# A change to a kernel

A Trainium2 kernel in raw Bass. Each change is traced through the code before it is run; then its result is given, and at the end why.

## The inputs

From the reference program:

~~~python
kernel_name = 'mk_recurrent_d1_jaxref_r4_b4a310'
~~~

The reference program's inputs, by name, type and shape:

~~~text
L0_attn_x: float32 [8, 512, 512]
L0_attn_Wq: float32 [512, 512]
L0_attn_Wk: float32 [512, 512]
L0_attn_Wv: float32 [512, 512]
L0_attn_Wo: float32 [512, 512]
L0_ffn_w_fc: float32 [2048, 512]
L0_ffn_w_proj: float32 [512, 2048]
~~~

## The kernel

This version passes the check below. Parts that the changes do not touch are left out, as marked.

~~~python
import itertools
from contextlib import ExitStack
import concourse.bass as bass
from concourse import mybir
F32 = mybir.dt.float32
F16 = mybir.dt.float16
BF16 = mybir.dt.bfloat16
ALU = mybir.AluOpType
ACT = mybir.ActivationFunctionType
AX_X = mybir.AxisListType.X
P = 128
NB, S, D = 8, 512, 512
H, DK = 16, 32
NF = DK // 2
F = 4 * D
NT = S // P
ND = D // P
FC = F // P
HS = P // NF
GH = P // DK
NG = H // GH
KS = 3 * DK
SPLITS = 3
# ... lines 24 to 30 left out
PROBS = 1280
ROUNDS = [(i, h, 1) for i in (3, 2) for h in range(H)]
ROUNDS += [r for h in range(0, H, 4) for r in ((0, h, 4), (1, h, 2), (1, h + 2, 2))]
NR = len(ROUNDS)
SHORT = [r for r in range(NR) if ROUNDS[r][0] == 0]
LONG = [r for r in range(NR) if ROUNDS[r][0] > 0]
# ... lines 37 to 50 stand in the diff
LN_EARLY = 6
IN_BANK_1 = LONG.index(max(r for r in range(NR) if S_BANKS[r % NSB] == 1)) + 1
# ... lines 53 to 77 stand in the diff
            return ctx.enter_context(nc.sbuf_tensor(name, shape, dt))
        def sem(name):
            return ctx.enter_context(nc.semaphore(name))
# ... lines 81 to 87 stand in the diff
        probs = arena[:]
        arena_f = arena[:].rearrange("p a b c -> p (a b c)")
        hid = arena_f[:, 0:8192].bitcast(F16).rearrange("p (s f t) -> p s f t", s=2, f=FC)
        rope_prods = arena_f[:, 8192:10240].rearrange("p (k t) -> p k t", k=4)
        result = rope_prods
        xr_buf = sb("xr_buf", [P, NT, D], F32)
# ... lines 94 to 99 left out
        mix = sb("mix", [P, 2, S], F32)
# ... lines 101 to 111 left out
        split_buf = sb("split_buf", [P, 2, 4, S], F16)
        split_f = split_buf[:].rearrange("p a b t -> p (a b t)").bitcast(F32)
        squares = [xh_buf[:, k, :] for k in SQ_SLOTS]
        ctx_f32 = split_f[:, 0:1024].rearrange("p (a t) -> p a t", a=2)
        inv_spread = split_f[:, 1024:1536]
        invT = split_f[0:SPLITS * H, 1536:1536 + S // 2].bitcast(F16)
# ... lines 118 to 124 stand in the diff
        ident32 = sb("ident32", [P, P], F32)
        mask_q = sb("mask_q", [P, P], BF16)
        selector = sb("selector", [SPLITS * H, H, DK], F16)
        ones32 = sb("ones32", [P, 1], F32)
        ones16 = sb("ones16", [P, P], F16)
        mean_var = sb("mean_var", [P, NT, 2], F32)
# ... lines 131 to 151 stand in the diff
        tab_dma, ones_dma = sem("tab_dma"), sem("ones_dma")
        consts = sem("consts")
        w_max_ready, w_max_all = sem("w_max_ready"), sem("w_max_all")
        w_abs_part, w_abs_dve, w_abs_ready, w_abs_all = sem("w_abs_part"), sem("w_abs_dve"), sem("w_abs_ready"), sem("w_abs_all")
        attn_scl_step, ffn_scl_step = sem("attn_scl_step"), sem("ffn_scl_step")
# ... lines 157 to 159 left out
        rowsum_ps, rowsum_kept = sem("rowsum_ps"), sem("rowsum_kept")
# ... lines 161 to 172 left out
        wo_ps, scaled_ready, result_ready = sem("wo_ps"), sem("scaled_ready"), sem("result_ready")
# ... lines 174 to 176 left out
        down_ps, down_kept = sem("down_ps"), sem("down_kept")
# ... lines 178 to 181 left out
        invT_ps, invT_ready = sem("invT_ps"), sem("invT_ready")
        selector_step = sem("selector_step")
        maxT_ps, maxT_ready = sem("maxT_ps"), sem("maxT_ready")
        sums_read, ffn_step, var_ready, rstd_ready = sem("sums_read"), sem("ffn_step"), sem("var_ready"), sem("rstd_ready")
        ln_ready = sem("ln_ready")
        centred, tanh_ready, gate_ready = sem("centred"), sem("tanh_ready"), sem("gate_ready")
        st_ps, probs_ready, probs_masked, pv_ps = sem("st_ps"), sem("probs_ready"), sem("probs_masked"), sem("pv_ps")
        spread_ps, spread_kept, ctx_ready = sem("spread_ps"), sem("spread_kept"), sem("ctx_ready")
        ctx_hi, ctx_lo = sem("ctx_hi"), sem("ctx_lo")
        S_Q, S_K, S_V, S_O, INV, EXP_SCALE, SVO = 0, 1, 2, 3, 4, 8, 9
        G_FC, G_PROJ, INV_G, DIV, INV_DIV, BIT_EPS_G, HALF_GP, MINUS_LIFT = 10, 11, 12, 13, 15, 17, 18, 19
# ... lines 193 to 210 left out
        KEPT_IN_UP = {0: fu[5:7], 1: fu[7:8], 2: fu[8:10], 3: fu[10:11], 4: fu[11:12], 6: fu[12:13], 7: fu[13:14], 8: fu[14:15], 9: fu[15:16]}
        OUT_TURNS_AFTER_QK = [[], ou[0:1], ou[1:2], ou[2:3], ou[3:4], [], [], []]
# ... lines 213 to 219 stand in the diff
        def ring(u):
            return rings[u >= n_first][:, u % 4]
        def rounded_unit(u):
            return rounded[u // 2 % 2][:, u % 2, :]
# ... lines 224 to 229 left out
        def _(sp):
            def load_weight(raw, w, n):
                sp.dma_start(raw, w.rearrange("(c p) d -> p c d", p=P)).then_inc(w_dma[n], 16)
# ... lines 233 to 259 left out
            def body(b, first=False, last=False):
# ... lines 261 to 266 left out
                for pair in range(4):
# ... lines 268 to 276 left out
                    order = ((0, 0, 1), (0, 1, 0))[pair // 2]
# ... lines 278 to 282 left out
                def load_next():
                    sp.dma_start(x_sb, x[b + 1].rearrange("(t p) d -> p t d", p=P)).then_inc(x_dma, 16)
# ... lines 285 to 288 left out
                sp.wait_ge(maxT_ready, b + 1)
                sp.dma_start(q_stack[KS:KM, :, :], maxT[:, :]).then_inc(max_dma, 16)
# ... lines 291 to 296 left out
            body(0, first=True)
# ... lines 298 to 304 stand in the diff
                    sp.wait_ge(result_ready, (NB - 1) * NT + 1)
                else:
                    sp.wait_ge(last_ready, t)
                sp.dma_start(out[NB - 1].rearrange("(t p) d -> t p d", p=P)[t], result[:, t, :]).then_inc(out_dma, 16)
            sp.wait_ge(out_dma, NB * NT * 16)
        @block.tensor
        def _(pe):
            pe.wait_ge(consts, 1)
            def turn_weights(first, end):
                for u in range(first, end):
# ... lines 315 to 319 left out
                    for k in range(8 if n_first <= u < n_first + n_tern else 0):
                        mm = pe.transpose(banks[:, turn_bank(u) + k // 4, (k % 4) * P:(k % 4 + 1) * P],
                                          rounded_unit(u)[:, k * P:(k + 1) * P], ident32[:])
                    for k in range(8 if u < n_first or u >= n_first + n_tern else 0):
                        mm = pe.transpose(banks16[:, turn_bank(u), k * P:(k + 1) * P],
                                          ring(u)[:, k // 4, (k % 4) * P:(k % 4 + 1) * P], ident16[:])
                    mm.then_inc(w_turned, 1)
            def spread_largest(k, m, bank):
                pe.wait_ge(w_max_ready, k + 1)
                pe.matmul(banks[:, bank, 0:P], w_all[:, m:m + 1].broadcast_to([P, P]), ident32[:], start=True, stop=True).then_inc(w_max_all, 1)
            def add_magnitudes(m):
                pe.wait_ge(w_abs_ready, m + 1)
                pe.matmul(banks[:, 5 * m, 0:1], ones32[:].broadcast_to([P, P]), w_all[:, 4 + m:5 + m], start=True, stop=True
                          ).then_inc(w_abs_all, 1)
# ... lines 334 to 340 stand in the diff
                    for k, (a, r) in enumerate(((0, 0), (0, 1), (1, 0))):
                        lhs, rhs = hi_lo(a, r, c)
                        mm = pe.matmul(out_ap, lhs, rhs, start=(c == 0 and k == 0), stop=(c == n - 1 and k == 2))
                return mm
            def out_projection(b):
# ... lines 346 to 352 stand in the diff
                for t in range(OUT_EARLY, NT):
# ... lines 354 to 360 stand in the diff
                            yield
            def turn_tokens(b, t, first=False):
                if t == 0 and not first:
                    pe.wait_ge(probs_ready, b * H - 1)
                if t == 3 and not first:
                    pe.wait_ge(probs_ready, b * H)
                pe.wait_ge(xhat_ready, b * NT + t + 1)
                for c in range(ND):
                    mm = pe.transpose(banks[:, X_BANKS[t], c * P:(c + 1) * P], xhat[:, t, c * P:(c + 1) * P], ident32[:])
                mm.then_inc(xT_ps, 1)
            def last_out_products(b, t, groups):
                for c in groups:
                    for k, (a, r) in enumerate(((0, 0), (0, 1), (1, 0))):
                        mm = pe.matmul(banks[:, LAST_BANKS[t], :], ctxT[:, a, c, t * P:(t + 1) * P], voT[:, 1, r, c, :],
                                       start=(c == 0 and k == 0), stop=(c == NG - 1 and k == 2))
                return mm
            def last_out_projection(b):
                pe.wait_ge(ctx_lo, b * NG + NG - 1)
                for t in range(NT):
                    last_out_products(b, t, range(1 if t < NT - 1 else 0, NG - 1))
                pe.wait_ge(ctx_lo, b * NG + NG)
                for t in range(NT):
                    last_out_products(b, t, range(NG - 1, NG)).then_inc(wo_ps, 1)
            def body(b, first=False, last=False):
                for t in range(NT):
# ... lines 386 to 393 stand in the diff
                                   lambda a, r, c: (xT[:, a, c, t * P:(t + 1) * P], voT[:, 0, r, c, :]),
                                   ND, "v").then_inc(v_ps, 1)
# ... lines 396 to 401 left out
                for pair in range(4):
                    if pair >= 2:
                        pe.wait_ge(rope_prod_ready, b * 16 + 4 * (pair - 2) + 4)
                    if first:
                        pe.wait_ge(w_kept, ND + 2 * pair + 2)
# ... lines 407 to 443 left out
                for f in range(FC):
# ... lines 445 to 448 left out
                    else:
                        pe.wait_ge(sq_ready, b * FC + f - NUB + 1)
                    if first:
                        pe.wait_ge(w_kept, n_first + max(f // 2 + 1, 4))
                    for c in range(ND):
                        for part in range(2):
                            mm = pe.matmul(banks[:, UP_BANKS[f % NUB], :], fcT[:, c, f * P:(f + 1) * P], xT[:, part, c, :],
                                           start=(c == 0 and part == 0), stop=(c == ND - 1 and part == 1))
                    mm.then_inc(fc_ps, 1)
                    for u in TURNS_IN_UP.get(f, []) if first else []:
# ... lines 459 to 488 stand in the diff
                    ternary_row_sums()
                downs = itertools.chain(() if first else late_out_projection(b - 1), down())
                ahead = 0 if first else OUT_BESIDE_SCORES
# ... lines 492 to 498 stand in the diff
                        given += 1
# ... lines 500 to 504 left out
                for i in range(NT):
                    mm = pe.transpose(banks16[0:SPLITS * H, 1, i * P:(i + 1) * P],
                                      max_parts[:, i].rearrange("p s h -> p (s h)"), ident16[:])
# ... lines 508 to 518 stand in the diff
                    given += 1
                pe.wait_ge(sum_ready, b * len(LONG) + len(LONG))
                pe.wait_ge(short_summed, b * len(SHORT) + len(SHORT))
                def scores(h):
                    if h == 0 and first:
                        pe.wait_ge(ones_dma, 16 * SPLITS)
# ... lines 525 to 534 stand in the diff
                                       start=True, stop=True)
# ... lines 536 to 554 stand in the diff
                    if j == 2:
                        pe.wait_ge(probs_masked, 2 * (b * H + GH * (g + 1)))
                    if j == 0:
                        if g == 0:
# ... lines 559 to 564 stand in the diff
                        mm = pe.matmul(banks[k * DK:(k + 1) * DK, 6, j * P:S], v_sb[:, j, head * DK:(head + 1) * DK],
                                       probs[:, g % 2, k, at:at + n], start=(j == 0), stop=(j == NT - 1),
                                       tile_position=(0, k * DK))
                    if j == NT - 1:
                        mm.then_inc(pv_ps, 1)
                for g in range(NG + 1):
                    for k in range(GH):
                        if g < NG:
                            scores(GH * g + k)
                        for _ in range(DOWN_PER_HEAD if g == 0 else 0):
# ... lines 575 to 582 stand in the diff
                            pe.wait_ge(probs_ready, b * H + H - 1)
                            pe.wait_ge(ctx_lo, b * NG + 1)
                            for t in range(NT - 1):
                                last_out_products(b, t, range(1))
                        if g == NG and not last:
# ... lines 588 to 594 left out
            spread_largest(0, 2, 1)
            turn_weights(0, 2)
            for t in range(2):
                turn_tokens(0, t, first=True)
# ... lines 599 to 605 stand in the diff
            body(NB - 1, last=True)
            last_out_projection(NB - 1)
        @block.scalar
        def _(act):
            def keep_weights(u):
# ... lines 611 to 614 left out
                if unit[0] == "fc":
                    dst = fcT[:, :, unit[1] * P:(unit[1] + 2) * P].rearrange("p c (o n) -> p o c n", o=2)
                    mm = nc.scalar.activation(dst, lifted.rearrange("p (o c n) -> p o c n", o=2, c=ND), ACT.Sign, bias=col(MINUS_LIFT))
                elif unit[0] == "proj":
                    _, o, f = unit
                    mm = nc.scalar.activation(projT[:, 4 * f:4 * f + 8, o * P:(o + 1) * P], lifted.rearrange("p (f n) -> p f n", f=8),
                                              ACT.Sign, bias=col(MINUS_LIFT))
                else:
                    _, m, o = unit
                    src = banks16[:, turn_bank(u), :].rearrange("p (s c n) -> p s c n", s=2, c=ND)
                    if m >= 2:
                        mm = nc.scalar.copy(voT[:, m - 2, :, :, o * P:(o + 1) * P], src)
                    for part, half in [(p, h) for p in range(2) for h in range(2)] if m < 2 else []:
                        part_src = src[:, part].rearrange("p c (h f two) -> p c f h two", h=GH, two=2)[:, :, :, :, half]
                        dst = qkT[:, m, part, :, o // 2, half, :].rearrange("p c (f h) -> p c f h", h=HS)
                        mm = nc.scalar.copy(dst[:, :, :, GH * (o % 2):GH * (o % 2) + GH], part_src)
# ... lines 631 to 657 left out
            def body(b, first=False, last=False):
# ... lines 659 to 687 left out
                def square(f):
                    act.wait_ge(hid_lo_ready, b * FC + f + 1)
                    if b == 1 and f == 0:
                        act.wait_ge(w_unit_ready, n_units)
                    if f > NSQ:
                        act.wait_ge(sq_added, b * (FC - 1) + f - NSQ)
                    dst = sq_sum[:] if f == 0 else squares[f % NSQ]
                    nc.scalar.activation(dst, banks[:, UP_BANKS[f % NUB], :], ACT.Square, scale=col(INV_G)).then_inc(sq_ready, 1)
                for f in range(FC):
                    act.wait_ge(fc_ps, b * FC + f + 1)
                    up = banks[:, UP_BANKS[f % NUB], :]
                    nc.scalar.activation(up, up, ACT.Gelu, scale=col(G_FC)).then_inc(gelu_ready, 1)
                    for u in KEPT_IN_UP.get(f, []) if first else []:
                        keep_weights(u)
                    if f == 0:
                        split_rotated(3)
                    if f >= 1:
                        square(f - 1)
                nc.scalar.preload_act_table(ACT.Exp)
# ... lines 707 to 713 stand in the diff
                        act.wait_ge(shifted, b * len(SHORT) + SHORT.index(r) + 1)
                        block = banks[:, S_BANKS[r % NSB], 0:n * keys]
                        nc.scalar.activation(block, block, ACT.Exp, scale=col(EXP_SCALE)).then_inc(short_exp, 1)
                    else:
                        if r < BIAS_DVE:
                            act.wait_ge(exp_bias_dve, b * BIAS_DVE + r + 1)
                        else:
                            act.wait_ge(exp_bias_ready, b * (len(LONG) - BIAS_DVE) + LONG.index(r) - BIAS_DVE + 1)
                        for k in range(n):
                            block = banks[:, S_BANKS[r % NSB], k * keys:(k + 1) * keys]
                            mm = nc.scalar.activation(block, block, ACT.Exp, scale=col(EXP_SCALE),
                                                      bias=exp_bias[:, i, h0 + k:h0 + k + 1],
# ... lines 726 to 735 stand in the diff
                for h in range(H):
                    g = h // GH
                    act.wait_ge(st_ps, b * H + h + 1)
                    if h % GH == 0 and g == 1 and not first:
# ... lines 740 to 749 stand in the diff
                                         scale=gate_scale[:, 0, t:t + 1]).then_inc(tanh_ready, 1)
                split_context(3)
            body(0, first=True)
            for b in range(1, NB - 1):
# ... lines 754 to 756 left out
        def _(dve):
# ... lines 758 to 761 left out
            def attn_step(k, ins):
                ins.then_inc(attn_scl_step, 1)
# ... lines 764 to 798 left out
            def scale_of(k, m, bank, floor):
                at = 3 * k + (k == 3)
                dve.wait_ge(w_max_all, k + 1)
                attn_step(at + 1, nc.vector.tensor_reduce(col(m), banks[:, bank, 0:P], AX_X, ALU.max))
                attn_step(at + 2, nc.vector.tensor_scalar(col(m), col(m), floor, None, ALU.max))
                attn_step(at + 3, nc.vector.reciprocal(col(INV + m), col(m)))
            def out_weights():
# ... lines 806 to 808 left out
                nc.vector.tensor_scalar(gate_scale[:, 1, :], gate_scale[:, 0, :], col(SVO), None, ALU.mult).then_inc(ffn_step, 1)
# ... lines 810 to 812 left out
            def absolute_sum(k):
                width = F * D // P // N_ABS
                nc.vector.tensor_reduce(w_part[:, k:k + 1], raw_fc.rearrange("p c d -> p (c d)")[:, k * width:(k + 1) * width],
                                        AX_X, ALU.add, apply_absolute_value=True).then_inc(w_abs_dve, 1)
            def first_weights():
# ... lines 818 to 820 left out
                scale_of(0, 2, 1, 1e-30)
                for u in range(ND):
# ... lines 823 to 829 stand in the diff
                split_tokens(0, (3,))
                for u in range(ND + 2, 2 * ND):
                    split_weights(u)
                largest(1)
                scale_of(2, 1, 5, 1e-12)
# ... lines 835 to 870 left out
            def scale_by_gate(b, sums, tiles, final=False):
                dve.wait_ge(rope_sum_ready, sums)
                if final:
# ... lines 874 to 880 stand in the diff
                        dve.wait_ge(scaled_ready, b * NT + t + 1)
                        nc.vector.tensor_tensor(result[:, t, :], result[:, t, :], xhat[:, t, :], ALU.add).then_inc(last_ready, 1)
            def normalise(b):
                dve.wait_ge(ln_ready, b + 1)
                for t in range(NT):
                    nc.vector.tensor_scalar(xhat[:, t, :], x_sb[:, t, :], ln[:, 6, t:t + 1], ln[:, 7, t:t + 1],
                                            ALU.mult, ALU.add).then_inc(xhat_ready, 1)
# ... lines 888 to 897 left out
            def body(b, first=False, last=False):
# ... lines 899 to 970 left out
                nc.vector.tensor_copy(maxT[:, :], banks16[0:SPLITS * H, 1, 0:S]).then_inc(maxT_ready, 1)
                mean, ex2 = ffn[:, 0, :], ffn[:, 1, :]
# ... lines 973 to 981 stand in the diff
                    dve.wait_ge(ffn_step, b * n_step + k)
                step(1, nc.vector.tensor_tensor(msq, mean, mean, ALU.mult))
# ... lines 984 to 989 stand in the diff
                step(6, nc.vector.scalar_tensor_tensor(gate_scale[:, 0, :], rstd, col(HALF_GP), nan_if_0, ALU.mult, ALU.mult))
                if not first:
                    step(7, nc.vector.tensor_scalar(gate_scale[:, 1, :], gate_scale[:, 0, :], col(SVO), None, ALU.mult))
                dve.wait_ge(sum_ready, b * len(LONG) + len(LONG))
                dve.wait_ge(short_summed, b * len(SHORT) + len(SHORT))
                dve.wait_ge(max_split, b + 1)
# ... lines 996 to 1012 stand in the diff
                    if g >= 1:
                        dve.wait_ge(ctx_ready, b * NG + g)
                    dve.wait_ge(spread_ps, b * NG + g + 1)
                    nc.vector.tensor_copy(inv_spread, banks[:, 7, :]).then_inc(spread_kept, 1)
# ... lines 1017 to 1025 stand in the diff
                                                   ALU.add, ALU.mult).then_inc(gate_ready, 1)
                for g in range(NG):
# ... lines 1028 to 1040 left out
            scale_by_gate(NB - 1, NB * 8, range(NT), final=True)
        @block.gpsimd
        def _(pool):
            nc.gpsimd.memset(ones32[:], 1.0)
            nc.gpsimd.memset(ones16[:], 1.0)
# ... lines 1046 to 1051 stand in the diff
            for ident in (ident16, ident32):
                nc.gpsimd.affine_select(ident[:], ident[:], [[-1, P]], ALU.not_equal, 1.0, base=0, channel_multiplier=1)
            for part in range(SPLITS):
                if part:
                    pool.wait_ge(selector_step, part)
                nc.gpsimd.affine_select(selector[:], selector[:], [[-1, H], [0, DK]], ALU.not_equal, 1.0 / INV_GROW,
                                        base=-H * part, channel_multiplier=1).then_inc(selector_step, 1)
# ... lines 1059 to 1092 left out
            def add_x(b, t):
                pool.wait_ge(resid_dma[t % 2], b * 32 + 16 * (t // 2) + 16)
                pool.wait_ge(scaled_ready, b * NT + t + 1)
                nc.gpsimd.tensor_tensor(result[:, t, :], result[:, t, :], resid[:, t % 2, :], ALU.add).then_inc(result_ready, 1)
            def add_half_of_x(b, t, half):
                cols = slice(half * D // 2, (half + 1) * D // 2)
                pool.wait_ge(resid_dma[t % 2], b * 32 + 16 * (t // 2) + 16)
                pool.wait_ge(scaled_ready, b * NT + t + 1)
# ... lines 1101 to 1103 left out
            def body(b, first=False, last=False):
                for pair in range(4):
                    for half in range(2):
                        pool.wait_ge(rot_hi_ready, b * 8 + 2 * pair + half + 1)
                        nc.gpsimd.tensor_tensor(split_buf[:, pair % 2, 2 + half, :], rope_sum[:, pair % 2, half, :],
                                                split_buf[:, pair % 2, half, :], ALU.subtract).then_inc(rot_lo_ready, 1)
                if not first:
                    for t in range(2):
                        add_x(b - 1, t)
                for f in range(1, FC):
                    pool.wait_ge(sq_ready, b * FC + f + 1)
                    if f >= 2:
                        pool.wait_ge(sq_added, b * (FC - 1) + f - 1)
                    nc.gpsimd.tensor_tensor(sq_sum[:], sq_sum[:], squares[f % NSQ], ALU.add).then_inc(sq_added, 1)
# ... lines 1118 to 1139 left out
                def split_context(g):
                    pool.wait_ge(ctx_hi, b * NG + g + 1)
                    nc.gpsimd.tensor_tensor(ctxT[:, 1, g, :], ctx_f32[:, g % 2, :], ctxT[:, 0, g, :], ALU.subtract).then_inc(ctx_lo, 1)
# ... lines 1143 to 1181 left out
~~~

## The check

Each version is built for the chip and then run in the instruction-level simulator with its race detector on. The run must end, and the outputs must be finite and agree with the reference within bounds. A version can fail by a data race, a semaphore race, a deadlock, NaN or inf, wrong values, a read of memory that it has not written, or a refusal by the build. The simulator fills memory that was never written with NaN and refuses most reads of bytes that still belong to an earlier tile.

## Change 1, to the kernel above

~~~diff
--- before.py
+++ after.py
@@ -37,14 +37,14 @@
 SUM_LAG = 2
 UP_BANKS = (1, 0, 2)
 NUB = len(UP_BANKS)
-S_BANKS = (3, 4, 5, 2, 1)
+S_BANKS = (3, 4, 0, 2, 1)
 NSB = len(S_BANKS)
 UP_END = {UP_BANKS[f % NUB]: f + 1 for f in range(FC)}
 EARLY = 3
 SQ_SLOTS = (0, 1, 3)
 NSQ = len(SQ_SLOTS)
 OUT_MATMULS = 3 * D // P
-OUT_EARLY = 2
+OUT_EARLY = 1
 OUT_BESIDE_SCORES = (NT - OUT_EARLY) * OUT_MATMULS
 BIAS_DVE = 4
 LN_STEPS = 9
@@ -53,25 +53,28 @@
 N_ABS = 8
 ABS_ACT = 3
 DOWN_MATMULS = 2 * FC
+DOWN_BANKS = (7, 5, 6)
+N_HALF = 2 * (NT - 1)
+DW = D + 2
 DOWN_BESIDE_SCORES = (NT - 1) * DOWN_MATMULS
 EXP_COLS = [sum(n * ((i + 1) * P + 412) if i else 940 for i, _, n in ROUNDS[:r + 1]) for r in range(NR)]
-FIRST_LEAD = (0, 0, 11, 13, 16)
-LEAD = (0, 0, 11, 17, 20)
+FIRST_LEAD = (0, 2, 11, 13, 16)
+LEAD = (0, 4, 11, 17, 20)
 def given_after_rounds(lead, total):
     return [lead[r] if r < NSB else lead[-1] + (total - lead[-1]) * EXP_COLS[r - NSB] // EXP_COLS[-1] for r in range(NR)]
 def round_behind(given, matmuls):
     return 1 + min(r for r in range(NR) if given[r] >= matmuls)
 FIRST_GIVEN = given_after_rounds(FIRST_LEAD, DOWN_BESIDE_SCORES)
 GIVEN = given_after_rounds(LEAD, OUT_BESIDE_SCORES + DOWN_BESIDE_SCORES)
-FIRST_KEEP_DOWN = tuple(round_behind(FIRST_GIVEN, (t + 1) * DOWN_MATMULS) for t in range(2))
-KEEP_DOWN = tuple(round_behind(GIVEN, OUT_BESIDE_SCORES + (t + 1) * DOWN_MATMULS) for t in range(2))
+FIRST_KEEP_DOWN = tuple(round_behind(FIRST_GIVEN, (h + 1) * DOWN_MATMULS // 2) for h in range(4))
+KEEP_DOWN = tuple(round_behind(GIVEN, OUT_BESIDE_SCORES + (h + 1) * DOWN_MATMULS // 2) for h in range(4))
 SCALED_AFTER = {round_behind(GIVEN, (t + 1 - OUT_EARLY) * OUT_MATMULS): t for t in range(OUT_EARLY, NT)}
 RESIDUAL_AFTER = {r + 2 + half: (t, half) for r, t in SCALED_AFTER.items() for half in range(2)}
 DOWN_BESIDE_EXP = 12
-LAST_BANKS = (3, 4, 5, 0)
+LAST_BANKS = (0, 1, 2, 3)
 DOWN_PER_HEAD = 4
 DOWN_BEFORE_MAXIMA = DOWN_BESIDE_SCORES + 8
-X_BANKS = (3, 4, 5, 2)
+X_BANKS = (0, 1, 2, 3)
 def program(nc, x, w_q, w_k, w_v, w_o, w_fc, w_proj, rope_cos, rope_sin, out, norm_row):
     with ExitStack() as ctx:
         def sb(name, shape, dt):
@@ -81,7 +84,8 @@
         qkT = sb("qkT", [P, 2, 2, ND, 2, 2, P], F16)
         voT = sb("voT", [P, 2, 2, ND, D], F16)
         fcT = sb("fcT", [P, ND, F], F16)
-        projT = sb("projT", [P, FC, D], F16)
+        proj_ones = sb("proj_ones", [P, FC, DW], F16)
+        projT = proj_ones[:, :, 1:D + 1]
         stacks = sb("stacks", [P, 2, H, S], F16)
         q_stack, k_stack = stacks[:, 0], stacks[:, 1]
         arena = sb("arena", [P, 2, GH, PROBS], F32)
@@ -118,7 +122,9 @@
         sq_sum = xh_buf[:, 2, :]
         v_sb = sb("v_sb", [P, NT, D], F32)
         ctxT = sb("ctxT", [P, 2, NG, S], F16)
-        gate = sb("gate", [P, NT, D], F32)
+        gate_sum = sb("gate_sum", [P, NT, D + 1], F32)
+        gate = gate_sum[:, :, 1:D + 1]
+        gate_f = gate_sum[:].rearrange("p t c -> p (t c)")
         resid = sb("resid", [P, 2, D], F32)
         w_rowsum = sb("w_rowsum", [P, D], F16)
         ident16 = sb("ident16", [P, P], F16)
@@ -131,21 +137,22 @@
         ln = sb("ln", [P, 8, NT], F32)
         norm_c = sb("norm_c", [P, NT], F32)
         minus_half = sb("minus_half", [P, NT], F32)
-        ffn = sb("ffn", [P, 12, NT], F32)
+        ffn = mix[:, 1, 256:256 + 12 * NT].rearrange("p (k t) -> p k t", k=12)
         gate_scale = sb("gate_scale", [P, 2, NT], F32)
-        w_part = ffn[:].rearrange("p k t -> p (k t)")[:, 0:2 * N_ABS]
+        w_part = ln[:].rearrange("p k t -> p (k t)")[:, 0:2 * N_ABS]
         w_all = sb("w_all", [P, 6], F32)
         scl = sb("scl", [P, 20], F32)
-        raw_attn = [gate[:], ctxT[:].rearrange("p a b t -> p (a b t)").bitcast(F32).rearrange("p (a t) -> p a t", a=ND),
+        raw_attn = [gate_f[:, 0:ND * D].rearrange("p (c d) -> p c d", c=ND), ctxT[:].rearrange("p a b t -> p (a b t)").bitcast(F32).rearrange("p (a t) -> p a t", a=ND),
                     v_sb[:], xhat]
         raw_fc = stacks[:].rearrange("p a h t -> p (a h t)").bitcast(F32).rearrange("p (c d) -> p c d", c=FC)
         raw_proj = arena_f[:, 0:8192].rearrange("p (c d) -> p c d", c=ND)
         rings = [split_buf[:].rearrange("p a (b s) t -> p (a b) s t", s=2),
                  arena_f[:, 0:2048].bitcast(F16).rearrange("p (b s t) -> p b s t", b=4, s=2)]
-        rounded = [gate[:].rearrange("p (s a) t -> p s (a t)", s=2),
+        rounded = [gate_f[:, 0:NT * D].rearrange("p (s c) -> p s c", s=2),
                    ctxT[:].rearrange("p a b t -> p (a b t)").bitcast(F32).rearrange("p (s c) -> p s c", s=2)]
         magnitudes = resid[:].rearrange("p a t -> p (a t)")
         banks = ctx.enter_context(nc.psum_tensor("banks", [P, 8, 512], F32))
+        banks_f = banks[:].rearrange("p b c -> p (b c)")
         banks16 = banks[:].rearrange("p b c -> p (b c)").bitcast(F16).rearrange("p (b c) -> p b c", b=8)
         st_region = [banks[:, 0:3, :].rearrange("p b c -> p (b c)"), banks[:, 3:6, :].rearrange("p b c -> p (b c)")]
         w_dma = [sem(f"w_dma{i}") for i in range(6)]
@@ -213,7 +220,7 @@
         OUT_KEPT_BEFORE_ROPE = [ou[0:1], ou[1:3], ou[3:4], []]
         def turn_bank(u):
             if u < 3:
-                return (6, 7, 0)[u]
+                return (6, 7, 5)[u]
             if n_first <= u < n_first + n_tern:
                 return 6 if u % 2 == n_first % 2 else 0 if u < n_first + 4 else 3
             return 6 + (u + 1) % 2
@@ -298,7 +305,7 @@
             for b in range(1, NB - 1):
                 body(b)
             body(NB - 1, last=True)
-            sp.wait_ge(sums_read, NB)
+            sp.wait_ge(sums_read, 2 * NB)
             sp.dma_start(xhat, x[NB - 1].rearrange("(t p) d -> p t d", p=P)).then_inc(last_x_dma, 16)
             for t in range(NT):
                 if t == 0:
@@ -334,7 +341,7 @@
             def ternary_row_sums():
                 pe.wait_ge(w_kept, n_first + n_tern)
                 for f in range(FC):
-                    mm = pe.matmul(banks[:, 7, :], ones16[:], projT[:, f, :], start=(f == 0), stop=(f == FC - 1))
+                    mm = pe.matmul(banks[:, 6, :], ones16[:], projT[:, f, :], start=(f == 0), stop=(f == FC - 1))
                 mm.then_inc(rowsum_ps, 1)
             def three_products(out_ap, hi_lo, n, key):
                 for c in range(n):
@@ -346,7 +353,7 @@
                 for t in range(OUT_EARLY):
                     if t == 0:
                         pe.wait_ge(ctx_lo, b * NG + NG)
-                    three_products(banks[:, 6 + t % 2, :],
+                    three_products(banks[:, 7 - t % 2, :],
                                    lambda a, r, c: (ctxT[:, a, c, t * P:(t + 1) * P], voT[:, 1, r, c, :]),
                                    NG, "o").then_inc(wo_ps, 1)
             def late_out_projection(b):
@@ -354,7 +361,7 @@
                     pe.wait_ge(scaled_ready, b * NT + t - 1)
                     for c in range(NG):
                         for k, (a, r) in enumerate(((0, 0), (0, 1), (1, 0))):
-                            mm = pe.matmul(banks[:, 6 + t % 2, :], ctxT[:, a, c, t * P:(t + 1) * P], voT[:, 1, r, c, :],
+                            mm = pe.matmul(banks[:, 7 - t % 2, :], ctxT[:, a, c, t * P:(t + 1) * P], voT[:, 1, r, c, :],
                                            start=(c == 0 and k == 0), stop=(c == NG - 1 and k == 2))
                             if c == NG - 1 and k == 2:
                                 mm.then_inc(wo_ps, 1)
@@ -386,8 +393,6 @@
                     pe.wait_ge(xlo_ready, b * NT + t + 1)
                     if t == 0 and first:
                         pe.wait_ge(w_kept, ND)
-                    if t == 1 and first:
-                        pe.wait_ge(attn_scl_step, 4)
                     if t >= 2:
                         pe.wait_ge(v_ready, b * NT + t - 1)
                     three_products(banks[:, t % 2, :],
@@ -459,30 +464,40 @@
                         turn_weights(u, u + 1)
                     if first and f == 0:
                         add_magnitudes(1)
-                    if f >= FC - EARLY:
+                    if FC - EARLY <= f < FC - 1:
                         score_round(f - (FC - EARLY))
                 def down():
-                    for t in range(NT):
-                        if t < 2 and not first:
-                            pe.wait_ge(scaled_ready, b * NT - 1 + t)
-                        if t == 0:
+                    for h in range(N_HALF):
+                        t, low = h // 2, h % 2
+                        cols = slice(low * (D // 2 + 1), D // 2 + 1 + low * D // 2)
+                        if t == NT - 2:
+                            cols = slice(1 + low * D // 2, (D // 2 + 1) + low * (D // 2 + 1))
+                        if h == 0:
                             pe.wait_ge(sq_ready, b * FC + FC - 2)
-                        if t == 1 and first:
+                        if h == 0 and not first:
+                            pe.wait_ge(scaled_ready, b * NT - 1)
+                        if h == 2 and not first:
+                            pe.wait_ge(scaled_ready, b * NT)
+                        if h == 2 and first:
                             pe.wait_ge(rowsum_kept, 1)
-                        if t >= 2:
-                            pe.wait_ge(down_kept, b * 2 + t - 1)
-                        order = [(f, part) for f in range(FC) for part in range(2)]
-                        if t == NT - 1:
-                            order = [(f, part) for part in range(2) for f in range(FC)]
-                        for f, part in order:
-                            if t == 0 and part == 0:
+                        if h >= 3:
+                            pe.wait_ge(down_kept, b * 4 + h - 2)
+                        for f in range(FC):
+                            if h == 0:
                                 pe.wait_ge(hid_lo_ready, b * FC + f + 1)
-                            lhs = hid[:, part, f, t * P:(t + 1) * P]
-                            ends = dict(start=(f == 0 and part == 0), stop=(f == FC - 1 and part == 1))
-                            if t < NT - 1:
-                                pe.matmul(banks[:, 0, t:t + 1], lhs, ones16[:, 0:1], **ends)
-                            mm = pe.matmul(banks[:, 6 + t % 2, :], lhs, projT[:, f, :], **ends)
-                            if ends["stop"]:
+                            for part in range(2):
+                                mm = pe.matmul(banks[:, DOWN_BANKS[h % 3], 0:cols.stop - cols.start],
+                                               hid[:, part, f, t * P:(t + 1) * P], proj_ones[:, f, cols],
+                                               start=(f == 0 and part == 0), stop=(f == FC - 1 and part == 1))
+                            if f == FC - 1:
+                                mm.then_inc(down_ps, 1)
+                            yield
+                    pe.wait_ge(down_kept, b * 4 + 4)
+                    for part in range(2):
+                        for f in range(FC):
+                            mm = pe.matmul(banks[:, 7, :], hid[:, part, f, S - P:S], projT[:, f, :],
+                                           start=(f == 0 and part == 0), stop=(f == FC - 1 and part == 1))
+                            if f == FC - 1 and part == 1:
                                 mm.then_inc(down_ps, 1)
                             yield
                 if first:
@@ -492,7 +507,7 @@
                 given_after = FIRST_GIVEN if first else GIVEN
                 given = 0
                 for r in range(NR):
-                    if r >= EARLY:
+                    if r >= EARLY - 1:
                         score_round(r)
                     while given < given_after[r]:
                         next(downs)
@@ -508,11 +523,11 @@
                 mm.then_inc(maxT_ps, 1)
                 for f in range(FC):
                     for part in range(2):
-                        pe.matmul(banks[:, 0, NT - 1:NT], hid[:, part, f, S - P:S], ones16[:, 0:1],
+                        pe.matmul(banks[:, 6, D // 2 + 1:D // 2 + 2], hid[:, part, f, S - P:S], ones16[:, 0:1],
                                   start=(f == 0 and part == 0), stop=(f == FC - 1 and part == 1))
                 pe.wait_ge(sq_added, b * (FC - 1) + FC - 1)
                 for t in range(NT):
-                    mm = pe.matmul(banks[:, 0, NT + t:NT + t + 1], sq_sum[:, t * P:(t + 1) * P], ones32[:], start=True, stop=True)
+                    mm = pe.matmul(banks[:, 6, D // 2 + 2 + t:D // 2 + 3 + t], sq_sum[:, t * P:(t + 1) * P], ones32[:], start=True, stop=True)
                 mm.then_inc(sq_ps, 1)
                 while given < ahead + NT * DOWN_MATMULS - DOWN_BESIDE_EXP:
                     next(downs)
@@ -525,10 +540,10 @@
                     if h == 0:
                         pe.wait_ge(max_dma, (b + 1) * 16)
                     if h == 1:
-                        pe.wait_ge(sums_read, b + 1)
+                        pe.wait_ge(centred, b * NT + 1)
                     if h >= 2:
                         pe.wait_ge(probs_ready, b * H + h - 1)
-                    ps = st_region[(h + 1) % 2]
+                    ps = st_region[h % 2]
                     for j in (0, 1, 3, 2):
                         at, n = KEY_COLS[j], S - j * P
                         mm = pe.matmul(ps[:, at:at + n], k_stack[0:KM, h, j * P:(j + 1) * P], q_stack[0:KM, h, j * P:S],
@@ -536,19 +551,11 @@
                     mm.then_inc(st_ps, 1)
                 def turn_inverses():
                     pe.wait_ge(inv_split, b + 1)
-                    pe.wait_ge(centred, b * NT + NT - 1)
+                    pe.wait_ge(centred, b * NT + 1)
                     for i in range(NT):
                         mm = pe.transpose(banks16[0:SPLITS * H, 6, i * P:(i + 1) * P],
                                           inv_parts[:, i].rearrange("p s h -> p (s h)"), ident16[:])
                     mm.then_inc(invT_ps, 1)
-                def spread_inverses(g):
-                    if g == 0:
-                        pe.wait_ge(invT_ready, b + 1)
-                        pe.wait_ge(centred, b * NT + NT)
-                    else:
-                        pe.wait_ge(spread_kept, b * NG + g)
-                    pe.matmul(banks[:, 7, :], selector[:, GH * g:GH * (g + 1), :].rearrange("p h d -> p (h d)"), invT,
-                              start=True, stop=True).then_inc(spread_ps, 1)
                 def weigh(g, j):
                     if j == 0:
                         pe.wait_ge(probs_masked, 2 * (b * H + GH * (g + 1)) - 1)
@@ -559,6 +566,11 @@
                             pe.wait_ge(invT_ready, b + 1)
                         else:
                             pe.wait_ge(ctx_ready, b * NG + g)
+                    if j == 1:
+                        if g == 0:
+                            pe.wait_ge(centred, b * NT + NT)
+                        pe.matmul(banks[:, 7, :], selector[:, GH * g:GH * (g + 1), :].rearrange("p h d -> p (h d)"), invT,
+                                  start=True, stop=True).then_inc(spread_ps, 1)
                     at, n = KEY_COLS[j], S - j * P
                     for k in range(GH):
                         head = GH * g + k
@@ -575,8 +587,6 @@
                             next(downs, None)
                         if g == 0 and k == GH - 1:
                             turn_inverses()
-                        if g > 0 and k == (1 if g == 1 else 0):
-                            spread_inverses(g - 1)
                         if g > 0 and k > 0:
                             weigh(g - 1, k - 1)
                         if g == NG and k == 0 and last:
@@ -599,7 +609,7 @@
             for t in range(2, NT):
                 turn_weights(t, t + 1)
                 turn_tokens(0, t, first=True)
-            spread_largest(1, 0, 1)
+            spread_largest(1, 0, 4)
             body(0, first=True)
             for b in range(1, NB - 1):
                 body(b)
@@ -707,7 +717,7 @@
                 square(FC - 1)
                 if first:
                     act.wait_ge(rowsum_ps, 1)
-                    nc.scalar.copy(w_rowsum[:], banks[:, 7, :]).then_inc(rowsum_kept, 1)
+                    nc.scalar.copy(w_rowsum[:], banks[:, 6, :]).then_inc(rowsum_kept, 1)
                 for r, (i, h0, n) in enumerate(ROUNDS):
                     keys = (i + 1) * P
                     if r in SHORT:
@@ -726,10 +736,11 @@
                                                       accum_out=row_sum[:, i, h0 + k:h0 + k + 1])
                         mm.then_inc(sum_ready, 1)
                     kept_down = FIRST_KEEP_DOWN if first else KEEP_DOWN
-                    if r in kept_down:
-                        t = kept_down.index(r)
-                        act.wait_ge(down_ps, b * NT + t + 1)
-                        nc.scalar.copy(gate[:, t, :], banks[:, 6 + t % 2, :]).then_inc(down_kept, 1)
+                    for h in range(4):
+                        if r == kept_down[h]:
+                            act.wait_ge(down_ps, b * (N_HALF + 1) + h + 1)
+                            first_col, n = h % 2 * (D // 2 + 1), D // 2 + 1 - h % 2
+                            nc.scalar.copy(gate_sum[:, h // 2, first_col:first_col + n], banks[:, DOWN_BANKS[h % 3], 0:n]).then_inc(down_kept, 1)
                 def split_context(g):
                     act.wait_ge(ctx_ready, b * NG + g + 1)
                     nc.scalar.copy(ctxT[:, 0, g, :], ctx_f32[:, g % 2, :]).then_inc(ctx_hi, 1)
@@ -740,10 +751,13 @@
                         act.wait_ge(out_dma, b * NT * 16)
                     if h % GH == 0 and g >= 2:
                         act.wait_ge(pv_ps, b * NG + g - 1)
-                    nc.scalar.activation(probs[:, g % 2, h % GH, :], st_region[(h + 1) % 2][:, 0:PROBS], ACT.Exp,
+                    nc.scalar.activation(probs[:, g % 2, h % GH, :], st_region[h % 2][:, 0:PROBS], ACT.Exp,
                                          scale=col(EXP_SCALE)).then_inc(probs_ready, 1)
+                    if h % GH == 0 and g >= 2:
+                        split_context(g - 2)
                 if not last:
                     split_tokens(b + 1)
+                split_context(2)
                 for t in range(NT):
                     act.wait_ge(centred, b * NT + NT)
                     nc.scalar.activation(tanh_sb[:, t, :], gate[:, t, :], ACT.Tanh,
@@ -823,7 +837,7 @@
                     split_weights(u)
                 largest(0)
                 split_tokens(0, (0,))
-                scale_of(1, 0, 1, 1e-12)
+                scale_of(1, 0, 4, 1e-12)
                 split_weights(ND)
                 split_tokens(0, (1, 2))
                 split_weights(ND + 1)
@@ -874,7 +888,7 @@
                     dve.wait_ge(gate_ready, b * NT + NT)
                 for t in tiles:
                     dve.wait_ge(wo_ps, b * NT + t + 1)
-                    nc.vector.scalar_tensor_tensor(result[:, t, :], banks[:, LAST_BANKS[t] if final else 6 + t % 2, :],
+                    nc.vector.scalar_tensor_tensor(result[:, t, :], banks[:, LAST_BANKS[t] if final else 7 - t % 2, :],
                                                    gate_scale[:, 1, t:t + 1], gate[:, t, :], ALU.mult, ALU.mult).then_inc(scaled_ready, 1)
                     if final and t:
                         dve.wait_ge(last_x_dma, 16)
@@ -973,9 +987,11 @@
                 neg_mean, msq, var, var_eps = (ffn[:, k, :] for k in range(2, 6))
                 var_inv, nan_if_0, rstd, half_scale = (ffn[:, k, :] for k in range(6, 10))
                 dve.wait_ge(sq_ps, b + 1)
-                nc.vector.tensor_scalar(ffn[:, 0:2, :].rearrange("p k t -> p (k t)"), banks[:, 0, 0:2 * NT], 1.0 / F, None,
-                                        ALU.mult).then_inc(sums_read, 1)
-                dve.wait_ge(sums_read, b + 1)
+                sums = ffn[:, 0:2, :].rearrange("p k t -> p (k t)")
+                dve.wait_ge(down_kept, b * 4 + 4)
+                nc.vector.tensor_scalar(sums[:, 0:2], gate_sum[:, 0:2, 0], 1.0 / F, None, ALU.mult).then_inc(sums_read, 1)
+                nc.vector.tensor_scalar(sums[:, 2:2 * NT], banks[:, 6, D // 2:D // 2 + 2 * NT - 2], 1.0 / F, None, ALU.mult).then_inc(sums_read, 1)
+                dve.wait_ge(sums_read, 2 * b + 2)
                 n_step = 7
                 def step(k, ins):
                     ins.then_inc(ffn_step, 1)
@@ -984,6 +1000,13 @@
                 step(2, nc.vector.tensor_tensor(var, ex2, msq, ALU.subtract))
                 nc.vector.tensor_scalar(var_eps, var, col(BIT_EPS_G), None, ALU.add).then_inc(var_ready, 1)
                 step(3, nc.vector.tensor_scalar(neg_mean, mean, -1.0, None, ALU.mult))
+                def centre(t, product):
+                    nc.vector.scalar_tensor_tensor(gate[:, t, :], w_rowsum[:], neg_mean[:, t:t + 1], product, ALU.mult, ALU.add
+                                                   ).then_inc(centred, 1)
+                dve.wait_ge(down_ps, b * (N_HALF + 1) + N_HALF)
+                halves = banks[:, 5:7, 0:D // 2]
+                nc.vector.scalar_tensor_tensor(gate[:, 2, :].rearrange("p (a c) -> p a c", a=2), w_rowsum[:].rearrange("p (a c) -> p a c", a=2),
+                                               neg_mean[:, 2:3], halves, ALU.mult, ALU.add).then_inc(centred, 1)
                 step(4, nc.vector.reciprocal(var_inv, var))
                 step(5, nc.vector.tensor_tensor(nan_if_0, var, var_inv, ALU.mult))
                 dve.wait_ge(rstd_ready, b + 1)
@@ -996,17 +1019,12 @@
                 nc.vector.reciprocal(row_sum[:], row_sum[:]).then_inc(inv_ready, 1)
                 dve.wait_ge(inv_ready, b + 1)
                 split_parts(inv_parts, row_sum[:], INV_GROW, inv_step, b * 3, inv_split)
-                for t in range(NT):
-                    if t == NT - 1:
-                        dve.wait_ge(invT_ps, b + 1)
-                        nc.vector.tensor_copy(invT, banks16[0:SPLITS * H, 6, 0:S]).then_inc(invT_ready, 1)
-                    if t < 2:
-                        dve.wait_ge(down_kept, b * 2 + t + 1)
-                    else:
-                        dve.wait_ge(down_ps, b * NT + t + 1)
-                    nc.vector.scalar_tensor_tensor(gate[:, t, :], w_rowsum[:], neg_mean[:, t:t + 1],
-                                                   gate[:, t, :] if t < 2 else banks[:, 6 + t % 2, :],
-                                                   ALU.mult, ALU.add).then_inc(centred, 1)
+                for t in range(2):
+                    centre(t, gate[:, t, :])
+                dve.wait_ge(invT_ps, b + 1)
+                nc.vector.tensor_copy(invT, banks16[0:SPLITS * H, 6, 0:S]).then_inc(invT_ready, 1)
+                dve.wait_ge(down_ps, b * (N_HALF + 1) + N_HALF + 1)
+                centre(NT - 1, banks[:, 7, :])
                 def finish_context(g):
                     if g >= 2:
                         dve.wait_ge(ctx_lo, b * NG + g - 1)
@@ -1017,9 +1035,6 @@
                     dve.wait_ge(spread_kept, b * NG + g + 1)
                     dve.wait_ge(pv_ps, b * NG + g + 1)
                     nc.vector.tensor_tensor(ctx_f32[:, g % 2, :], banks[:, 6, :], inv_spread, ALU.mult).then_inc(ctx_ready, 1)
-                    if g < NG - 1:
-                        dve.wait_ge(ctx_ready, b * NG + g + 1)
-                        nc.vector.tensor_copy(ctxT[:, 0, g, :], ctx_f32[:, g % 2, :]).then_inc(ctx_hi, 1)
                 def finish_gate(t):
                     dve.wait_ge(tanh_ready, b * NT + t + 1)
                     nc.vector.scalar_tensor_tensor(gate[:, t, :], tanh_sb[:, t, :], 1.0, gate[:, t, :],
@@ -1046,6 +1061,8 @@
             nc.gpsimd.memset(ident16[:], 0.0)
             nc.gpsimd.memset(ident32[:], 0.0)
             nc.gpsimd.memset(mask_q[:], 0.0)
+            for edge in (0, D + 1):
+                nc.gpsimd.memset(proj_ones[:, :, edge:edge + 1], 1.0)
             nc.gpsimd.memset(selector[:], 0.0)
             nc.gpsimd.memset(minus_half[:], -0.5).then_inc(ln_step, 1)
             pool.wait_ge(ln_step, 1)
~~~

### Trace

1. Hunks in diff order.
   - Constants: `S_BANKS` third entry 5→0, `OUT_EARLY` 2→1 (so `OUT_BESIDE_SCORES` = 36), new `DOWN_BANKS`, `N_HALF` = 6, `DW` = 514, leads, keep rounds, `LAST_BANKS`, `X_BANKS`.
   - Buffers: `proj_ones` holds `projT` between two columns of ones; `gate_sum` holds `gate`; `ffn` moves into `mix`; `w_part` moves into `ln`; views are rebuilt.
   - `turn_bank(2)` 0→5; SP's `sums_read` target doubles; the row sums go to bank 6.
   - Out projection: banks `7 - t % 2`. The `attn_scl_step` wait in the v loop goes.
   - `down()` in column halves; sums in bank 6, columns 256 to 261.
   - `scores` use `st_region[h % 2]`; the spread matmul moves into `weigh`.
   - Second spread: bank 4. ACT keeps four halves and takes over every `ctx_hi` copy.
   - DVE: new `sums` reads and reordered `centred`. Pool: edge memsets.

2. Column arithmetic of `down()`. For t = 0, 1 the slices are 0:257 and 257:513; for t = 2 they are 1:257 and 257:514. Widths are 257, 256, 256, 257, all within 512. The sum for t = 2 lands in bank 6 column 256, the one for t = 3 in 257, the squares in 258 to 261. DVE reads 256:262, six elements into `sums[:, 2:8]`. Columns 0 and 513 are written by the Pool memsets. A later `start` in bank 6 clears bits and not data, as the Trainium skill's PSUM page states, and the h = 5 group has already ended. The layout agrees.

3. Do the three banks of `down()` rotate safely? h = 0..5 use 7, 5, 6, 7, 5, 6. h = 3 waits for `down_kept` 1, h = 4 for 2, h = 5 for 3, and the last tile in bank 7 waits for 4. There are 6·16 + 32 = 128 yields, equal to `NT * DOWN_MATMULS`. `down_ps` gains 7 per batch, matching `N_HALF + 1`. Banks 5 and 6 are read by the first `centred` instruction, and `scores(1)` and `turn_inverses` wait for `centred, b * NT + 1`. Those waits cover the reuse.

4. Banks 0 to 3 for tokens. Head 14 uses region 0 and head 15 region 1. `turn_tokens` waits for `probs_ready, b * H - 1` at t = 0, so head 14 of the previous batch is done, and for `b * H` at t = 3, which frees bank 3. `last_out_products` on banks 0 to 2 waits for `b * H + H - 1`, also enough. v tile t = 0 writes bank 0 after `xlo_ready` 1, and t = 1 bank 1 after `xlo_ready` 2, which follow the reads of those same token tiles. The removed `attn_scl_step` wait guarded bank 1 against `spread_largest(1, 0, 1)`, which is now in bank 4 on both PE and DVE.

5. The moved `ctx_hi` copies. ACT runs `split_context(0)` after the exp of head 8 and `split_context(1)` after head 12. `ctx_ready` for group 0 needs `weigh(0, ·)`, whose first three calls precede `scores(8)`; the j = 3 call is in lines left out. DVE's `finish_context(2)` waits for `ctx_lo, b * NG + 1`, fed by that first split, and no printed wait closes a cycle here. Pool's order of masks and splits is left out.

6. `OUT_EARLY` = 1: who produces out tile t = 1 now? In `out_projection`, `for t in range(OUT_EARLY)` gives t = 0 alone. Tiles 1, 2, 3 come from `late_out_projection(b - 1)`, which is the front of `downs`. That iterator is built after the loop `for f in range(FC)` of the up projection, so in batch 1 `wo_ps` cannot reach 0·4 + 2 = 2 before PE has finished that loop. DVE's scaling of tile 1 stands behind `dve.wait_ge(wo_ps, b * NT + t + 1)`, so `scaled_ready` cannot reach 2 before that either, wherever the unseen call to `scale_by_gate` stands.

7. Who waits for tile 1 earlier? Pool's `body` has, unchanged:
   `if not first: for t in range(2): add_x(b - 1, t)`.
   The bound is the literal 2, matching the old `OUT_EARLY`. At b = 1, `add_x(0, 1)` executes `pool.wait_ge(scaled_ready, 0 * NT + 2)`. Only after it does Pool enter `for f in range(1, FC)`, which increments `sq_added`. Pool's batch 0 body gives `sq_added` = 15 and no more.

8. Does PE's up loop need those additions? ACT's `square(f)` has `if f > NSQ: act.wait_ge(sq_added, b * (FC - 1) + f - NSQ)`. With b = 1, `NSQ` = 3, f = 4 it needs 16, and the counter stays at 15. So `sq_ready` stops at 16 + 4 = 20 (f = 0..3 done). PE's up loop waits for `sq_ready, b * FC + f - NUB + 1`; at f = 7 that is 16 + 7 − 3 + 1 = 21. PE stops at f = 7 and never reaches f = 13, let alone `late_out_projection`.

9. Could anything break the ring? `wo_ps` is incremented in the printed lines only by `out_projection`, `late_out_projection` and `last_out_projection`; the last follows `body(NB - 1)`. PE's score rounds start at f = 13. `scaled_ready` is incremented behind the `wo_ps` wait. The ring is Pool on `scaled_ready` 2 → DVE's scaling of tile 1, behind `wo_ps` 2 → PE on `sq_ready` 21 → ACT on `sq_added` 16 → Pool. Before the change `out_projection` supplied tiles 0 and 1, so the same Pool line could pass.

10. Is tile 1 also added by the other path? `RESIDUAL_AFTER` is derived from `SCALED_AFTER`, whose range starts at `OUT_EARLY`, so it now holds t = 1 as halves too. The residual of tile 1 would then be scheduled twice if the left-out code walks that map. This agrees with the literal having been left behind, and would only matter past the stop.

11. Remaining places. Bank 1 holds `spread_largest(0, 2, 1)` when token tile 1 is transposed at the start; `turn_weights(0, 2)` stands between, and its waits are left out. `w_part` over `ln` depends on left-out uses of `ln`. Round 2 in bank 0 follows up tile f = 13 through `UP_END`, with `score_round` left out. `sums_read` gains 2 per batch, agreeing with `2 * b + 2` and SP's `2 * NB`. None of these gives a proven fault.

12. Weighing: batch 0 skips both `add_x` and the late projection, and should run through. In batch 1 the four-engine ring is certain on every schedule, since each wait needs an increment placed behind another wait of the ring. The possible faults in left-out lines are weaker. The forecast is that the run stops in batch 1's up projection, with PE at f = 7.

Verdict before the run: it deadlocks (chance of passing: 4 in 100).

### Result

The version deadlocked.

~~~text
DeadlockException: Deadlock detected!
simulate(): machine quiescent with 56 timeline(s) still parked — deadlock:
  core 0 I-11568: parked on SemWait { wait: SyncWait { sync_type: semaphore, id: 158, ant_name: Some("gelu_ready"), wait_mode: sem_ge_imm, wait_value: Some(23), wait_reg: None }, receive_overhead_ns: 7 }
  core 0 I-14145: parked on SemWait { wait: SyncWait { sync_type: semaphore, id: 155, ant_name: Some("scaled_ready"), wait_mode: sem_ge_imm, wait_value: Some(2), wait_reg: None }, receive_overhead_ns: 35 }
[cut]
~~~

## Trying a fix

Steps 7 to 9 found it: `scaled_ready` 2 is the wait of `add_x(0, 1)`, and `gelu_ready` 23 fits ACT held in `square(4)`, after 22 increments. The message is cut. Pool's literal 2 must follow `OUT_EARLY`; step 10's halves then likely add tile 1 once.

~~~diff
--- before.py
+++ after.py
@@ -1126,5 +1126,5 @@
                                                 split_buf[:, pair % 2, half, :], ALU.subtract).then_inc(rot_lo_ready, 1)
                 if not first:
-                    for t in range(2):
+                    for t in range(OUT_EARLY):
                         add_x(b - 1, t)
                 for f in range(1, FC):
~~~

Pool then waits early for tile 0 alone, which `out_projection` supplies, so `sq_added` can pass 15 and the up loop can end. By the arithmetic of `GIVEN`, tile 1 falls to rounds 6 and 7 of `RESIDUAL_AFTER`, with no key shared with tiles 2 and 3. A left-out literal in SP's output or residual loads, or a race over `ffn` in `mix`, could still show. Passing is somewhat more likely than not. Chance of passing: 66 in 100.

The patched version passed the check.

The patched version passed, so the ring is gone, and its other waits and counts held in the simulator; it was not run on a chip. The patch cures the fault: it adds no order and gives up nothing the change set out to do. That tile 1 is then added once, in halves, rests on left-out lines that walk `RESIDUAL_AFTER`; the pass supports that guess without showing those lines.

## Why change 1 failed

A loop must not wait for a tile whose producer depends on work queued behind that wait. Pool's additions to `sq_added` are queued behind its loop and the late phase depends on them, so where it stands the loop can wait only for tiles that the early phase makes. Before the change `OUT_EARLY` was 2, so `out_projection` supplied both tiles of Pool's literal `range(2)`. The rule comes from the code: each wait in the ring can be met only after another wait of the ring. These are semaphore waits in the program, and the Trainium skill's page on hangs lists unsatisfiable waits as a cause, so a chip would hang too (not run).

The trace in hindsight. Steps 6 to 9 decided the outcome, and they hold. The second addition of tile 1 in step 10 rests on left-out code that walks `RESIDUAL_AFTER`; the patched version drops the early `add_x` of tile 1 and passes. Step 1 places the sums in bank 6, columns 256 to 261. That holds for tiles 2 and 3 and for the squares; the sums of tiles 0 and 1 come out in column 0 of banks 7 and 6 and are kept in `gate_sum`. What step 4 says of `xlo_ready`, the end of step 5 and the doubts of step 11 also rested on left-out lines. The stop in batch 1 did not settle them, but the patched version keeps the rest of the change and passed the simulator.

To carry over. When a constant that splits work between an early and a late phase changes, search every engine's program for literals equal to its old value, and check for each wait on a moved tile whether the late producer itself depends on work queued behind that wait.
